# A change to a kernel

A Trainium2 kernel in raw Bass. Each change is traced through the code before it is run; then its result is given, and at the end why.

## The inputs

The reference program's inputs, by name, type and shape:

~~~text
x: float32 [6250, 96]
src: int32 [100000]
dst: int32 [100000]
edge_attr_96: float32 [100000, 96]
L0_gnn_W_edge: float32 [96, 96]
L0_gnn_b_edge: float32 [96]
L0_gnn_eps: float32 []
L0_gnn_W1: float32 [96, 96]
L0_gnn_b1: float32 [96]
L0_gnn_W2: float32 [96, 96]
L0_gnn_b2: float32 [96]
L1_gnn_W_sd: float32 [96, 96]
L1_gnn_b_sd: float32 [96]
L1_gnn_W_ds: float32 [96, 96]
L1_gnn_b_ds: float32 [96]
~~~

## The kernel

This version passes the check below. Parts that the changes do not touch are left out, as marked.

~~~python
from contextlib import ExitStack
import concourse.bass as bass
from concourse import mybir
F32, F16, I32 = mybir.dt.float32, mybir.dt.float16, mybir.dt.int32
ALU, ACT, AX = mybir.AluOpType, mybir.ActivationFunctionType, mybir.AxisListType
N, E, D = 6250, 100000, 96
P = 128
B = 125
NB = N // B
HT = 8
CH = -(-E // (2 * HT * P))
TILES = 2 * HT * CH
TC = -(-TILES // P)
TT = TC * P
W = 32
ACCW = N + W + 6
# ... lines 17 to 19 left out
GW = G * NB
# ... lines 21 to 32 left out
def norm_buffers(sb, tag):
    return [sb(f"{tag}_{n}", [B, NB, w], F32) for n, w in (("stats", 6), ("mv", 2), ("var", 1), ("inv", 1), ("off", 1), ("tmp", 1))]
def statistics(nc, dve, link, norm, X, k, b0, nb, s_sq):
    stats, mv, var = norm[:3]
    for b in range(b0, b0 + nb):
        last = nc.vector.bn_stats(stats[:, b, :], X[:, b, :])
# ... lines 39 to 56 left out
def apply_norm(nc, act, norm, X, k, b0, nb, s_nm, s_ap):
    act.wait_ge(s_nm, k + 1)
    for b in range(b0, b0 + nb):
        last = nc.scalar.activation(X[:, b, :], X[:, b, :], ACT.Identity, bias=norm[4][:, b, :], scale=norm[3][:, b, :])
    last.then_inc(s_ap, 1)
def gnn(nc, x, xT, dst_t, near, dst_et, src_et, src_gather, eaT, weT, w1T, b1, w2T, eps, wsdT, wdsT, bsd, bds, out):
# ... lines 63 to 68 left out
    def sem(name):
        return whole.enter_context(nc.semaphore(name))
    with whole:
        sb = sb_in(whole)
        carrier = {e: sem(f"carrier_{e}") for e in ("pool", "dve")}
        acc = sb("acc", [P, max(ACCW, NB * 2 * D)], F32)
        X = sb("X", [B, NB, D], F32)
        rounds = sb("rounds", [1, 2], I32)
        nidx = sb("nidx", [P, GC], I32)
        thr = sb("thr", [P, 2, GC], F32)
        mask = sb("mask", [P, GC], F32)
        tile_f = sb("tile_f", [P, 2, GC], F32)
        tile_i = sb("tile_i", [P, 2, GC], I32)
        ruler = sb("ruler", [P, 2, P], F32)
        ones = sb("ones", [P, P], F32)
        rnf = sb("rnf", [1, 2], F32)
        rni = sb("rni", [1, 2], I32)
        iota16 = sb("iota16", [P, B], F16)
        keytab = sb("keytab", [P, GW], F16)
        ident = sb("ident", [P, P], F32)
        ident16 = sb("ident16", [P, P], F16)
        odeg = sb("odeg", [B, NB], F32)
        ideg = sb("ideg", [B, NB], F32)
        scl = sb("scl", [B, 2, NB], F32)
        coef = sb("coef", [B, 2, NB], F32)
        bias = [sb(f"bias{k}", [B, D], F32) for k in range(2)]
        layer0 = ExitStack()
        sb = sb_in(layer0)
        dloc = sb("dloc", [P, TILES], F32)
        hi_et = sb("hi_et", [P, TILES], F16)
        lo_et = sb("lo_et", [P, TILES], F16)
        iotaw = sb("iotaw", [P, W], F32)
        first = sb("first", [1, TILES], I32)
        di = sb("di", [P, TT], I32)
        qi = sb("qi", [P, TILES], I32)
        wide = sb("wide", [P, 4, P], F32)
        cols = sb("cols", [P, 2 * TC], F32)
        row = sb("row", [P, 2 * TC, P], F32)
        up_i = sb("up_i", [P, TT], I32)
        up = sb("up", [P, TT], F32)
        down = sb("down", [P, TT], F32)
# ... lines 110 to 115 stand in the diff
        s_we, s_one = sem("s_we"), sem("s_one")
        X_BLOCKS = 10
        s_x2 = [sem(f"s_x2{b}") for b in range(0, NB, X_BLOCKS)]
        ea_in = [sem(f"ea_in{h}") for h in range(2)]
        idx_in = [sem(f"idx_in{h}") for h in range(2)]
        xg_in = [sem(f"xg_in{k}") for k in range(4)]
        def load_sources(sp, h, i):
            sp.dma_start(idx[h][:, :], src_gather[bass.ds(i * 2 + h, 1), :, :].rearrange("a p t -> (a p) t")).then_inc(idx_in[h], 16)
        def load_attributes(sp, h, i):
            sp.dma_start(ea[h][0:D, :], eaT[:, bass.ds(i * (2 * HT * P) + h * HT * P, HT * P)]).then_inc(ea_in[h], 16)
        def gather_sources(k):
            h, q = divmod(k, 2)
            for j in range(4):
                nc.gpsimd.indirect_dma_start(out=msg[k][:, j, 0:D], out_offset=None, in_=x[:, :],
                                             in_offset=bass.IndirectOffsetOnAxis(ap=idx[h][:, 4 * q + j:4 * q + j + 1], axis=0)
                                             ).then_inc(xg_in[k], 16)
        tmin = row[:, 0:TC, :].rearrange("p c t -> p (c t)")
        tmax = row[:, TC:2 * TC, :].rearrange("p c t -> p (c t)")
        def high(dve, link, s, q):
            link(nc.vector.tensor_scalar(q, s, 8389.0, None, ALU.mult))
            link(nc.vector.tensor_scalar(q, q, 20, None, ALU.arith_shift_right))
        def rows(dve, link, k0, k1, s_wide, s_row, pr):
            for k in range(k0, k1):
                if k - k0 >= 4:
                    dve.wait_ge(s_row, k - k0 - 3)
                nc.vector.tensor_scalar(wide[:, k % 4, :], ones[:, :], cols[:, k:k + 1], None, ALU.mult).then_inc(s_wide, 1)
            for n, k in enumerate(range(k0, k1, 4)):
                m = min(4, k1 - k)
                dve.wait_ge(s_row, k - k0 + m)
                link(nc.vector.tensor_copy(row[:, k:k + m, :], pr[n][:, 0:m, :]))
        def row_products(pe, k0, k1, s_wide, s_row, pr):
            for k in range(k0, k1):
                pe.wait_ge(s_wide, k - k0 + 1)
                nc.tensor.matmul(pr[(k - k0) // 4][:, (k - k0) % 4, :], wide[:, k % 4, :], ident[:, :],
                                 start=True, stop=True).then_inc(s_row, 1)
        with ExitStack() as scope:
            sb, ps = sb_in(scope), ps_in(scope)
            dei = sb("dei", [P, TILES], I32)
            sei = sb("sei", [P, TILES], I32)
            key_i = sb("key_i", [P, GW], I32)
            epsc = sb("epsc", [D, 1], F32)
            eps1 = sb("eps1", [D, 1], F32)
            pr = [ps(f"pr{i}", [P, 4, P], F32) for i in range(4)]
            s_di, s_dei, s_sei, s_x, s_eps, s_b = sem("s_di"), sem("s_dei"), sem("s_sei"), sem("s_x"), sem("s_eps"), sem("s_b")
            s_const, s_id, s_wide, s_row, s_v, s_e1, s_acc = (sem("s_const"), sem("s_id"), sem("s_wide"), sem("s_row"),
                                                              sem("s_v"), sem("s_e1"), sem("s_acc"))
            block = scope.enter_context(nc.Block())
            @block.sync
            def _(sp):
                for h in range(2):
                    load_sources(sp, h, 0)
# ... lines 167 to 172 stand in the diff
                sp.dma_start(bias[1][:, :], bds.broadcast_to([B, D])).then_inc(s_b, 16)
                for h in range(2):
                    load_attributes(sp, h, 0)
                sp.wait_ge(s_b, 32)
            @block.gpsimd
            def _(pool):
                nc.gpsimd.memset(ident[:, :], 0.0).then_inc(s_id, 1)
                nc.gpsimd.memset(ident16[:, :], 0.0).then_inc(s_id, 1)
                nc.gpsimd.memset(ones[:, :], 1.0).then_inc(s_const, 1)
                pool.wait_ge(s_id, 2)
                for m in (ident, ident16):
                    nc.gpsimd.affine_select(out=m[:, :], in_=m[:, :], compare_op=ALU.not_equal, fill=1.0, base=0,
                                            pattern=[[-1, P]], channel_multiplier=1).then_inc(s_id, 1)
# ... lines 186 to 191 stand in the diff
                    gather_sources(k)
            @block.tensor
            def _(pe):
                pe.wait_ge(s_id, 4)
                row_products(pe, 0, 2 * TC, s_wide, s_row, pr)
            @block.scalar
            def _(act):
                act.wait_ge(s_eps, 16)
                nc.scalar.activation(eps1[:, :], epsc[:, :], ACT.Copy, bias=1.0).then_inc(s_e1, 1)
                act.wait_ge(s_e1, 1)
                act.wait_ge(s_x, 16)
                nc.scalar.activation(acc[0:D, 0:N], acc[0:D, 0:N], ACT.Copy, scale=eps1[:, :]).then_inc(s_acc, 1)
            @block.vector
            def _(dve):
                made = [0]
                def link(ins):
                    made[0] += 1
# ... lines 209 to 215 stand in the diff
                dve.wait_ge(s_const, 1)
                rows(dve, link, 0, 2 * TC, s_wide, s_row, pr)
                dve.wait_ge(s_sei, 16)
                q = qi[:, :]
                high(dve, link, sei[:, :], q)
                nc.vector.tensor_copy(hi_et[:, :], q)
                nc.vector.scalar_tensor_tensor(out=lo_et[:, :], in0=q, scalar=-float(B), in1=sei[:, :], op0=ALU.mult, op1=ALU.add)
                dve.wait_ge(s_dei, 16)
                nc.vector.tensor_tensor(dloc[:, :], dei[:, :], tmin[:, 0:TILES], ALU.subtract)
                nc.vector.tensor_copy(first[:, :], tmin[0:1, 0:TILES])
                dve.wait_ge(s_const, 4)
                nc.vector.tensor_copy(iota16[:, :], up_i[:, 0:B])
                nc.vector.tensor_copy(iotaw[:, :], up_i[:, 0:W])
                nc.vector.tensor_copy(keytab[:, :], key_i[:, :])
                nc.vector.tensor_copy(thr[:, 0, :], thr_i[:, :])
                nc.vector.tensor_scalar(thr[:, 1, :], thr_i[:, :], float(G - 1), None, ALU.add)
                nc.vector.tensor_scalar(mask[:, :], thr_i[:, :], float(N), None, ALU.is_lt)
                nc.vector.tensor_scalar(down[:, :], up_i[:, :], -1.0, float(TT), ALU.mult, ALU.add)
                nc.vector.tensor_scalar(up[:, :], up_i[:, :], 1.0, None, ALU.add)
                link(nc.vector.tensor_tensor(reach[0][0:1, :], tmax[0:1, :], tmin[0:1, :], ALU.subtract))
                nc.vector.tensor_copy(ruler[:, 0, :], down[:, TT - P:TT])
                nc.vector.tensor_copy(ruler[:, 1, :], up[:, 0:P])
                link(nc.vector.tensor_reduce(rnf[:, 0:1], reach[0][0:1, :], AX.X, ALU.max))
                link(nc.vector.tensor_scalar(rni[:, 0:1], rnf[:, 0:1], float(W), None, ALU.add))
# ... lines 240 to 246 stand in the diff
            pm = [bank(ps, f"pm{q}")[:, 0:4 * D].rearrange("p (j f) -> p j f", j=4) for q in range(2)]
            pw = [bank(ps, f"pw{q}")[0:D + 1, 0:4 * W].rearrange("p (j w) -> p j w", j=4) for q in range(2)]
            pd = [bank(ps, f"pd{h}")[0:B, 0:NB] for h in range(2)]
            CREDIT = 2
            prod_done = [sem(f"prod_done{q}") for q in range(2)]
            sum_done = [sem(f"sum_done{q}") for q in range(2)]
            relu_done = [sem(f"relu_done{q}") for q in range(2)]
            hot_done = [sem(f"hot_done{q}") for q in range(2)]
            seg_done = [sem(f"seg_done{q}") for q in range(2)]
            added, s_rnd = sem("added"), sem("s_rnd")
            block = scope.enter_context(nc.Block())
            def count(eng):
                return eng.value_load(rounds[0:1, 0:1], min_val=1, max_val=N)
            def quarter(n, h):
# ... lines 261 to 267 stand in the diff
                        sp.wait_ge(sum_done[1], quarter(n - 1, h))
                        load_sources(sp, h, i)
                        sp.wait_ge(prod_done[1], quarter(n - 1, h))
                        load_attributes(sp, h, i)
                rnds = count(sp)
                with sp.Fori(0, rnds) as r:
                    with sp.Fori(1, CH) as i:
                        step(r, i)
                    with sp.If(sp.snap(rnds - r - 1)):
                        step(sp.snap(r + 1), 0)
            @block.gpsimd
            def _(pool):
                def step(r, i):
                    n = pool.snap(r * CH + i)
                    for h in range(2):
                        hold(pool, carrier["pool"], idx_in[h], n * 16 + 16)
                        for q in range(2):
                            hold(pool, carrier["pool"], seg_done[q], quarter(n - 1, h))
                            gather_sources(2 * h + q)
                rnds = count(pool)
                with pool.Fori(0, rnds) as r:
                    with pool.Fori(1, CH) as i:
                        step(r, i)
                    with pool.If(pool.snap(rnds - r - 1)):
                        step(pool.snap(r + 1), 0)
            @block.tensor
            def _(pe):
                for s in prod_done + seg_done:
                    pe.sem_inc(s, CREDIT)
                pe.wait_ge(s_we, 16)
                pe.wait_ge(s_one, 2)
                with pe.Fori(0, count(pe)) as r:
                    with pe.Fori(0, CH) as i:
                        n = pe.snap(r * CH + i)
                        def products(k):
                            h, q = divmod(k, 2)
                            if q == 0:
                                pe.wait_ge(ea_in[h], n * 16 + 16)
                            for j in range(4):
                                t = 4 * q + j
                                last = nc.tensor.matmul(pm[q][:, j, :], ea[h][:, t * P:(t + 1) * P], we[:, :], start=True, stop=True)
                            last.then_inc(prod_done[q], 1)
                        def segments(k):
                            h, q = divmod(k, 2)
                            pe.wait_ge(relu_done[q], quarter(n, h))
                            pe.wait_ge(hot_done[q], quarter(n, h))
                            for j in range(4):
                                nc.tensor.matmul(pw[q][:, j, :], msg[k][:, j, :], win[q][:, j, :], start=True, stop=True)
                            for j in range(4):
                                last = nc.tensor.matmul(pd[h][:, :], lo1[q][:, j, :], hi1[q][:, j, :],
                                                        start=(q == 0 and j == 0), stop=(q == 1 and j == 3))
                            last.then_inc(seg_done[q], 1)
                        products(0)
                        for k in range(1, 4):
                            products(k)
                            segments(k - 1)
                        segments(3)
            @block.scalar
            def _(act):
                for s in relu_done:
                    act.sem_inc(s, CREDIT)
                with act.Fori(0, count(act)) as r:
                    with act.Fori(0, CH) as i:
                        n = act.snap(r * CH + i)
                        for k in range(4):
                            act.wait_ge(sum_done[k % 2], quarter(n, k // 2))
                            nc.scalar.activation(msg[k][:, :, 0:D], msg[k][:, :, 0:D], ACT.Relu).then_inc(relu_done[k % 2], 1)
            @block.vector
# ... lines 336 to 345 stand in the diff
                    dve.load(regs, first[0:1, bass.ds(i * (2 * HT), 2 * HT)])
                    node = [dve.snap(g, min_val=0, max_val=N) for g in regs]
                    def onehots(k):
                        t0, q = i * (2 * HT) + 4 * k, k % 2
                        for table, ruler, hot, w in ((dloc, iotaw, win, W), (lo_et, iota16, lo1, B), (hi_et, iota16, hi1, NB)):
                            last = nc.vector.tensor_tensor(
                                hot[q][:, :, :], ruler[:, 0:w].unsqueeze(1).broadcast_to([P, 4, w]),
                                table[:, bass.ds(t0, 4)].unsqueeze(2).broadcast_to([P, 4, w]), ALU.is_equal)
                        last.then_inc(hot_done[q], 1)
                    def add_source(k):
                        dve.wait_ge(prod_done[k % 2], quarter(n, k // 2))
                        dve.wait_ge(xg_in[k], n * 64 + 64)
                        nc.vector.tensor_tensor(msg[k][:, :, 0:D], msg[k][:, :, 0:D], pm[k % 2][:, :, :], ALU.add).then_inc(sum_done[k % 2], 1)
                    def accumulate(k):
                        h, q = divmod(k, 2)
                        dve.wait_ge(seg_done[q], quarter(n, h))
                        for j in range(4):
                            a = acc[0:D + 1, bass.ds(node[4 * k + j], W)]
                            nc.vector.tensor_tensor(a, a, pw[q][:, j, :], ALU.add).then_inc(added, 1)
                            hold(dve, carrier["dve"], added, n * 18 + (4 * k + j + 1 + h))
                        if q:
                            nc.vector.tensor_tensor(odeg[:, :], odeg[:, :], pd[h][:, :], ALU.add).then_inc(added, 1)
                            hold(dve, carrier["dve"], added, n * 18 + 9 * (h + 1))
                    onehots(0)
                    add_source(0)
                    for k in range(1, 4):
                        onehots(k)
                        add_source(k)
                        accumulate(k - 1)
                    accumulate(3)
                with dve.Fori(0, count(dve)) as r:
                    EV = 3 + 4 * GC
                    nc.vector.memset(odeg[:, :], 0.0).then_inc(s_rnd, 1)
                    hold(dve, carrier["dve"], s_rnd, r * EV + 1)
                    with dve.Fori(0, GC) as c:
                        steps(r, c)
                        v = r * EV + c * 4
                        for e, (tiles, op, ruler) in enumerate(((tmax, ALU.is_ge, down), (tmin, ALU.is_le, up))):
                            nc.vector.scalar_tensor_tensor(out=reach[e][:, :], in0=tiles, scalar=thr[:, e, bass.ds(c, 1)], in1=ruler[:, :],
                                                           op0=op, op1=ALU.mult).then_inc(s_rnd, 1)
                            dve.wait_ge(s_rnd, v + (2 * e + 2))
                            nc.vector.tensor_reduce(ends[:, e, bass.ds(c, 1)], reach[e][:, :], AX.X, ALU.max).then_inc(s_rnd, 1)
                        hold(dve, carrier["dve"], s_rnd, v + 5)
                    done = [4 * GC + 1]
                    def link(ins):
                        done[0] += 1
                        ins.then_inc(s_rnd, 1)
                        dve.wait_ge(s_rnd, r * EV + done[0])
                    with dve.Fori(GC, CH) as i:
                        steps(r, i)
                    link(nc.vector.tensor_scalar(dloc[:, :], dloc[:, :], float(W), None, ALU.subtract))
                    nc.vector.tensor_scalar(first[:, :], first[:, :], float(W), float(N), ALU.add, ALU.min).then_inc(s_rnd, 1)
                    done[0] += 1
                    hold(dve, carrier["dve"], s_rnd, r * EV + done[0])
                    assert done[0] == EV, (done, EV)
        with ExitStack() as scope:
            ps = ps_in(scope)
            pdeg = bank(ps, "pdeg")
            t_v, t_deg, t_sq, t_din = sem("t_v"), sem("t_deg"), sem("t_sq"), sem("t_din")
            deg_rows = layer0.enter_context(nc.sbuf_tensor("deg_rows", [NB, B], F32))
            dg = layer0.enter_context(nc.sbuf_tensor("dg", [B, 2, NB], F32))
            dmax = layer0.enter_context(nc.sbuf_tensor("dmax", [B, 2, NB], F32))
            droot = layer0.enter_context(nc.sbuf_tensor("droot", [B, 2, NB], F32))
            dtmp = layer0.enter_context(nc.sbuf_tensor("dtmp", [B, 2, NB], F32))
            block = scope.enter_context(nc.Block())
# ... lines 411 to 419 stand in the diff
                nc.tensor.transpose(pdeg[0:B, 0:NB], deg_rows[:, :], ident[0:NB, 0:NB]).then_inc(t_deg, 1)
            @block.scalar
            def _(act):
                act.wait_ge(t_sq, 1)
                nc.scalar.activation(droot[:, :, :], dmax[:, :, :], ACT.Sqrt).then_inc(t_sq, 1)
            @block.vector
            def _(dve):
                made = [0]
                def link(ins):
                    made[0] += 1
                    ins.then_inc(t_v, 1)
                    dve.wait_ge(t_v, made[0])
                link(nc.vector.tensor_scalar(tile_f[:, 0, :], ends[:, 0, :], -1.0, float(TT), ALU.mult, ALU.add))
                link(nc.vector.tensor_scalar(tile_f[:, 0, :], tile_f[:, 0, :], float(TT - 1), None, ALU.min))
                link(nc.vector.tensor_scalar(tile_f[:, 1, :], ends[:, 1, :], -1.0, 0.0, ALU.add, ALU.max))
                for e in range(2):
                    nc.vector.tensor_copy(tile_i[:, e, :], tile_f[:, e, :])
                dve.wait_ge(t_deg, 1)
                link(nc.vector.tensor_copy(ideg[:, :], pdeg[0:B, 0:NB]))
                for k, deg in enumerate((odeg, ideg)):
                    link(nc.vector.tensor_scalar(dg[:, k, :], deg[:, :], 1.0, None, ALU.min))
                    link(nc.vector.tensor_scalar(dmax[:, k, :], deg[:, :], 1.0, None, ALU.max))
                dve.sem_inc(t_sq, 1)
                dve.wait_ge(t_sq, 2)
                link(nc.vector.reciprocal(droot[:, :, :], droot[:, :, :]))
                link(nc.vector.tensor_tensor(dtmp[:, :, :], droot[:, :, :], droot[:, :, :], ALU.mult))
                link(nc.vector.tensor_tensor(dtmp[:, :, :], dtmp[:, :, :], dmax[:, :, :], ALU.mult))
                link(nc.vector.tensor_scalar(dtmp[:, :, :], dtmp[:, :, :], -0.5, 1.5, ALU.mult, ALU.add))
                link(nc.vector.tensor_tensor(droot[:, :, :], droot[:, :, :], dtmp[:, :, :], ALU.mult))
                link(nc.vector.scalar_tensor_tensor(out=scl[:, :, :], in0=droot[:, :, :], scalar=SCALE, in1=dg[:, :, :],
                                                    op0=ALU.mult, op1=ALU.mult))
                link(nc.vector.tensor_scalar(coef[:, :, :], scl[:, :, :], 0.5 / SCALE / SCALE, None, ALU.mult))
                link(nc.vector.tensor_tensor(bias[0][:, :], bias[0][:, :], bias[1][:, :], ALU.add))
                link(nc.vector.tensor_scalar(bias[0][:, :], bias[0][:, :], 0.5, None, ALU.mult))
        layer0.close()
        edges = whole.enter_context(nc.sbuf_tensor("edges", [P, GC, 2, P], I32))
        near_in = sem("near_in")
        def gather_near(pool):
            for c in range(GC):
                nc.gpsimd.indirect_dma_start(out=edges[:, c, :, :].rearrange("p d e -> p (d e)"), out_offset=None, in_=near[:, :],
                                             in_offset=bass.IndirectOffsetOnAxis(ap=nidx[:, c:c + 1], axis=0)).then_inc(near_in, 16)
        yz = [whole.enter_context(nc.sbuf_tensor(f"yz{k}", [B, NB, 2 * D], F16)) for k in range(2)]
        chunks = [(c, min(4, NB - c)) for c in range(0, NB, 4)]
        with ExitStack() as scope:
            sb, ps = sb_in(scope), ps_in(scope)
            w1 = sb("w1", [D, D], F32)
            b1c = sb("b1c", [D, 1], F32)
            w2 = sb("w2", [D + 1, D], F32)
            CW = 4 * B
            h1 = [sb(f"h1{k}", [D + 1, CW], F32) for k in range(2)]
            norm = norm_buffers(sb, "m")
            wp = sb("wp", [D, 2, D], F32)
            xt = [sb(f"xt{k}", [D, CW], F32) for k in range(2)]
            ts = [sb(f"ts{k}", [B, 2, 4, D], F32) for k in range(4)]
            tile_dst = sb("tile_dst", [P, 2, GC, P], I32)
            hits = sb("hits", [P, GC, P], F32)
            edge = sb("edge", [P, 2, GC], F32)
            reach = sb("reach", [P, 1], F32)
            reach_w = sb("reach_w", [P, P], F32)
            ph_bank = bank(ps, "ph")
            ph = ph_bank[0:D, 0:CW]
            po = [bank(ps, f"po{k}")[0:B, :].rearrange("p (j f) -> p j f", j=4) for k in range(2)]
            pxt = bank(ps, "pxt")[0:D, 0:CW]
            pp = [ps(f"pp{k}", [P, 2, 512], F32)[0:B, :, 0:4 * D].rearrange("p a (j d f) -> p a j d f", j=2, d=2) for k in range(2)]
            s_w, s_h, s_hr, s_o, s_oa, s_v3, s_on, s_hi, s_lo = (sem("m_w"), sem("m_h"), sem("m_hr"), sem("m_o"), sem("m_oa"),
                                                                 sem("m_v"), sem("m_on"), sem("m_hi"), sem("m_lo"))
            s_sq, s_sr, s_nm, s_ap = sem("m_sq"), sem("m_sr"), sem("m_nm"), sem("m_ap")
# ... lines 487 to 493 stand in the diff
                sp.dma_start(w1[:, :], w1T).then_inc(s_w, 16)
                sp.dma_start(w2[:, :], w2T).then_inc(s_w, 16)
# ... lines 496 to 501 stand in the diff
                for e in range(2):
                    for c in range(GC):
                        nc.gpsimd.indirect_dma_start(out=tile_dst[:, e, c, :], out_offset=None, in_=dst_t[:, :],
                                                     in_offset=bass.IndirectOffsetOnAxis(ap=tile_i[:, e, c:c + 1], axis=0)).then_inc(t_in[e], 16)
                pool.wait_ge(t_near, 1)
                gather_near(pool)
                for k, (b0, nb) in enumerate(chunks):
                    pool.wait_ge(s_t, k + 1)
                    xb = X[:, b0:b0 + nb, :]
                    nc.gpsimd.tensor_tensor(xb, xb, bias[0][:, :].unsqueeze(1).broadcast_to([B, nb, D]), ALU.add)
                    for d in range(2):
                        pool.wait_ge(s_hi, 2 * k + d + 1)
                        nc.gpsimd.tensor_tensor(yz[d][:, b0:b0 + nb, D:2 * D], ts[k % 4][:, d, 0:nb, :], yz[d][:, b0:b0 + nb, 0:D],
                                                ALU.subtract).then_inc(s_lo, 1)
            @block.tensor
            def _(pe):
                pe.wait_ge(s_w, 80)
                pe.wait_ge(s_on, 2)
                def up_product(k):
                    b0, nb = chunks[k]
                    if k >= 1:
                        pe.wait_ge(s_hr, k)
                    nc.tensor.matmul(ph[:, 0:nb * B], w1[:, :], acc[0:D, b0 * B:(b0 + nb) * B], start=True, stop=True).then_inc(s_h, 1)
                def down_product(k):
                    pe.wait_ge(s_hr, k + 1)
                    if k >= 2:
                        pe.wait_ge(s_oa, k - 1)
                    for j in range(chunks[k][1]):
                        last = nc.tensor.matmul(po[k % 2][:, j, 0:D], h1[k % 2][:, j * B:(j + 1) * B], w2[:, :], start=True, stop=True)
                    last.then_inc(s_o, 1)
                def turn(k):
                    b0, nb = chunks[k]
                    pe.wait_ge(s_ap, k + 1)
                    if k >= 1:
                        pe.wait_ge(s_xt, k)
                    for j in range(nb):
                        last = nc.tensor.transpose(pxt[:, j * B:(j + 1) * B], X[:, b0 + j, :], ident[0:B, 0:B])
                    last.then_inc(s_t, 1)
                def project(k):
                    pe.wait_ge(s_xt, k + 1)
# ... lines 542 to 563 left out
            def _(act):
# ... lines 565 to 570 left out
                    nc.scalar.activation(h1[k % 2][0:D, 0:nb * B], ph[:, 0:nb * B], ACT.Relu, bias=b1c[:, :]).then_inc(s_hr, 1)
                def keep_turned(k):
                    nb = chunks[k][1]
                    act.wait_ge(s_t, k + 1)
                    if k >= 2:
                        act.wait_ge(s_pp, k - 1)
                    nc.scalar.activation(xt[k % 2][:, 0:nb * B], pxt[:, 0:nb * B], ACT.Copy).then_inc(s_xt, 1)
                def high_halves(k):
                    b0, nb = chunks[k]
                    for d in range(2):
                        act.wait_ge(s_ts, 2 * k + d + 1)
                        nc.scalar.activation(yz[d][:, b0:b0 + nb, 0:D], ts[k % 4][:, d, 0:nb, :], ACT.Copy).then_inc(s_hi, 1)
                up_relu(0)
                up_relu(1)
                for k, (b0, nb) in enumerate(chunks):
                    if k >= 2:
                        keep_turned(k - 2)
                    root(nc, act, norm, k, b0, nb, s_sq, s_sr)
                    if k + 2 <= last_k:
                        up_relu(k + 2)
                    if k >= 3:
                        high_halves(k - 3)
                    apply_norm(nc, act, norm, X, k, b0, nb, s_nm, s_ap)
                keep_turned(last_k - 1)
                high_halves(last_k - 2)
                keep_turned(last_k)
                high_halves(last_k - 1)
                high_halves(last_k)
            @block.vector
            def _(dve):
                made = [0]
                def link(ins):
                    made[0] += 1
                    ins.then_inc(s_v3, 1)
                    dve.wait_ge(s_v3, made[0])
                def scaled(k):
                    b0, nb = chunks[k]
                    dve.wait_ge(s_pp, k + 1)
                    if k >= 4:
                        dve.wait_ge(s_lo, 2 * (k - 3))
                    for d in range(2):
# ... lines 612 to 623 stand in the diff
                    link(nc.vector.tensor_tensor(edge[:, 1, :], tile_f[:, 1, :], edge[:, 1, :], ALU.add))
                    link(nc.vector.tensor_copy(nidx[:, :], edge[:, 0, :]))
                    link(nc.vector.tensor_scalar(nidx[:, :], nidx[:, :], STEP.bit_length() - 1, None, ALU.arith_shift_right))
                    link(nc.vector.tensor_scalar(nidx[:, :], nidx[:, :], float(NEAR - 1), None, ALU.min))
                    dve.sem_inc(t_near, 1)
                    link(nc.vector.scalar_tensor_tensor(out=edge[:, 1, :], in0=nidx[:, :], scalar=-float(STEP), in1=edge[:, 1, :],
                                                        op0=ALU.mult, op1=ALU.add))
                    link(nc.vector.tensor_tensor(edge[:, 1, :], edge[:, 1, :], mask[:, :], ALU.mult))
                    link(nc.vector.tensor_reduce(reach[:, :], edge[:, 1, :], AX.X, ALU.max))
                    nc.vector.tensor_scalar(reach_w[:, :], ones[:, :], reach[:, :], None, ALU.mult).then_inc(t_reach, 1)
                for k in range(2):
                    nc.vector.memset(h1[k][D:D + 1, :], 1.0).then_inc(s_on, 1)
                for k, (b0, nb) in enumerate(chunks):
                    dve.wait_ge(s_o, k + 1)
                    dve.wait_ge(s_x2[(b0 + nb - 1) // X_BLOCKS], 16)
                    xb = X[:, b0:b0 + nb, :]
                    nc.vector.tensor_tensor(xb, xb, po[k % 2][:, 0:nb, 0:D], ALU.add).then_inc(s_oa, 1)
                    dve.wait_ge(s_oa, k + 1)
# ... lines 642 to 649 stand in the diff
                link(nc.vector.tensor_scalar(rni[:, 1:2], rnf[:, 1:2], float(P - 1), float(P), ALU.add, ALU.max))
                link(nc.vector.tensor_scalar(rounds[:, 1:2], rni[:, 1:2], P.bit_length() - 1, None, ALU.arith_shift_right))
                for k in range(last_k - 2, last_k + 1):
                    scaled(k)
        z, y = yz
        agg = acc[0:B, 0:NB * 2 * D].rearrange("p (b f) -> p b f", b=NB)
        RING = 5
        LEAD = 3
        START = 64
        with ExitStack() as scope:
            sb, ps = sb_in(scope), ps_in(scope)
            T = [sb(f"T{k}", [B, NB, SW], F16) for k in range(2)]
            qn = sb("qn", [P, GC, P], I32)
            keyf = sb("keyf", [P, GC, P], F32)
            lof = sb("lof", [P, GC, P], F32)
            keyt = sb("keyt", [P, GC * P], F16)
            lot = sb("lot", [P, GC * P], F16)
            keys = [sb(f"keys{k}", [P, 2 * PAIRS], F16) for k in range(2)]
            los = [sb(f"los{k}", [P, 2 * PAIRS], F16) for k in range(2)]
            yst = [sb(f"yst{k}", [B, 2, 2 * D], F16) for k in range(2)]
            KO = [sb(f"KO{k}", [P, 2, GW], F16) for k in range(RING)]
            LO = [sb(f"LO{k}", [P, 2, B], F16) for k in range(RING)]
            TX = [sb(f"TX{k}", [B, 2, 2, B], F16) for k in range(2)]
            pt_bank = [bank(ps, f"pt{k}") for k in range(2)]
            pt = [b[0:B, 0:2 * GW].rearrange("p (g n) -> p g n", g=2) for b in pt_bank]
            px = [bank(ps, f"px{k}", F16)[0:B, 0:4 * P].rearrange("p (b h s) -> p b h s", b=2, h=2) for k in range(2)]
            pg = [bank(ps, f"pg{k}") for k in range(2)]
            pl_both = ps("pl", [P, 2, 512], F32)
            pl = [pl_both[:, k, :] for k in range(2)]
            pa = pl_both[0:B, :, 0:2 * D]
            cz = sb("cz", [B, 2, 2 * D], F32)
            g_zero = sem("g_zero")
            g_v = sem("g_v")
            keyed = sem("keyed")
            flipped = sem("flipped")
            tabled = sem("tabled")
            staged = sem("staged")
            y_in = sem("y_in")
            hot = sem("hot")
            pool_hot = sem("pool_hot")
            built = sem("built")
# ... lines 691 to 699 left out
            turns = [(b[:, 0:512].rearrange("p (c e) -> p c e", e=P), c, min(4, GC - c), d)
                     for d, banks in enumerate(((pt_bank[0], pt_bank[1], pg[0]), (pl[0], pl[1], pg[1])))
# ... lines 702 to 804 left out
            def _(act):
# ... lines 806 to 808 left out
                with act.Fori(0, count(act)) as r:
                    for n, (b, c0, m, d) in enumerate(turns):
# ... lines 811 to 813 left out
                    def step(b, u, k):
# ... lines 815 to 818 left out
                        for p in range(PAIRS):
# ... lines 820 to 823 left out
                            if b is not None:
                                act.wait_ge(built, done(b_at + p))
                                nc.scalar.activation(T[k][:, :, 2 * G * p:2 * G * (p + 1)].rearrange("s h (g d) -> s g h d", g=2),
                                                     pt[p % 2][:, :, :].rearrange("s g (h d) -> s g h d", h=NB), ACT.Copy).then_inc(kept, 1)
# ... lines 828 to 833 left out
            def _(dve):
# ... lines 835 to 837 left out
                with dve.Fori(0, count(dve)) as r:
# ... lines 839 to 848 left out
                    link(nc.vector.scalar_tensor_tensor(out=keyf[:, :, :], in0=keyf[:, :, :], scalar=float(NB), in1=qn[:, :, :],
# ... lines 850 to 867 left out
                    def step(b, u, k):
# ... lines 869 to 891 left out
                        if u is not None:
# ... lines 893 to 896 left out
                            for part in range(2):
                                for blk in range(2):
                                    a = X[:, bass.ds(u * 2 + blk, 1), :].rearrange("p b f -> p (b f)")
                                    last = nc.vector.scalar_tensor_tensor(out=a, in0=cz[:, blk, part * D:(part + 1) * D], scalar=coef[:, 1, bass.ds(u * 2 + blk, 1)],
                                                                          in1=a, op0=ALU.mult, op1=ALU.add)
                                if part == 0:
# ... lines 903 to 907 left out
        with ExitStack() as scope:
            sb, ps = sb_in(scope), ps_in(scope)
            wide_chunks = [(c, min(8, NB - c)) for c in range(0, NB, 8)]
# ... lines 911 to 915 left out
            def _(sp):
                ob = out.rearrange("(b p) f -> p b f", p=B)
                for k, (b0, nb) in enumerate(wide_chunks):
                    sp.wait_ge(f_ap, k + 1)
                    sp.dma_start(ob[:, b0:b0 + nb, :], X[:, b0:b0 + nb, :]).then_inc(f_out, 16)
# ... lines 921 to 927 left out
            def _(act):
                for k, (b0, nb) in enumerate(wide_chunks):
                    root(nc, act, norm, k, b0, nb, f_sq, f_sr)
                    apply_norm(nc, act, norm, X, k, b0, nb, f_nm, f_ap)
            @block.vector
            def _(dve):
# ... lines 934 to 938 left out
                for k, (b0, nb) in enumerate(wide_chunks):
                    dve.wait_ge(f_h, k + 1)
                    for b in range(b0, b0 + nb):
                        last = nc.vector.scalar_tensor_tensor(out=X[:, b, :], in0=agg[:, b, 0:D], scalar=coef[:, 0, b:b + 1],
                                                              in1=X[:, b, :], op0=ALU.mult, op1=ALU.add)
                    last.then_inc(f_a, 1)
                    dve.wait_ge(f_a, k + 1)
                    statistics(nc, dve, link, norm, X, k, b0, nb, f_sq)
# ... lines 947 to 950 left out
def kernel(x, src, dst, edge_attr_96, L0_gnn_W_edge, L0_gnn_b_edge, L0_gnn_eps, L0_gnn_W1, L0_gnn_b1, L0_gnn_W2, L0_gnn_b2,
# ... lines 952 to 966 left out
    ea = np.zeros((D, TILES * P), np.float32)
    ea[:, :E] = np.asarray(edge_attr_96).T
    arrays = {
# ... lines 970 to 975 left out
        "eaT": ea,
        "weT": with_bias(L0_gnn_W_edge, L0_gnn_b_edge),
# ... lines 978 to 992 left out
~~~

## The check

Each version is built for the chip and then run in the instruction-level simulator with its race detector on. The run must end, and the outputs must be finite and agree with the reference within bounds. A version can fail by a data race, a semaphore race, a deadlock, NaN or inf, wrong values, a read of memory that it has not written, or a refusal by the build. The simulator fills memory that was never written with NaN and refuses most reads of bytes that still belong to an earlier tile.

## Change 1, to the kernel above

~~~diff
--- before.py
+++ after.py
@@ -110,6 +110,7 @@
         reach = [sb(f"reach{k}", [P, TT], F32) for k in range(2)]
         thr_i = sb("thr_i", [P, GC], I32)
         ends = sb("ends", [P, 2, GC], F32)
+        we = sb("we", [D + 1, D], F32)
         ea = [sb(f"ea{h}", [D + 1, HT * P], F32) for h in range(2)]
         idx = [sb(f"idx{h}", [P, HT], I32) for h in range(2)]
         msg = [sb(f"msg{k}", [P, 4, D + 1], F32) for k in range(4)]
@@ -167,6 +168,7 @@
                 sp.dma_start(di[:, :].rearrange("p (c e) -> p c e", c=TC), dst_t.rearrange("(c p) e -> p c e", p=P)).then_inc(s_di, 16)
                 sp.dma_start(sei[:, :], src_et).then_inc(s_sei, 16)
                 sp.dma_start(dei[:, :], dst_et).then_inc(s_dei, 16)
+                sp.dma_start(we[:, :], weT).then_inc(s_we, 16)
                 sp.dma_start(epsc[:, :], eps.broadcast_to([D, 1])).then_inc(s_eps, 16)
                 sp.dma_start(acc[0:D, 0:N], xT).then_inc(s_x, 16)
                 sp.dma_start(bias[0][:, :], bsd.broadcast_to([B, D])).then_inc(s_b, 16)
@@ -186,6 +188,8 @@
                 nc.gpsimd.iota(up_i[:, :], pattern=[[1, TT]], base=0, channel_multiplier=0).then_inc(s_const, 1)
                 nc.gpsimd.iota(thr_i[:, :], pattern=[[G * P, GC]], base=0, channel_multiplier=G).then_inc(s_const, 1)
                 nc.gpsimd.iota(key_i[:, :], pattern=[[1, NB], [NB, G]], base=1, channel_multiplier=0).then_inc(s_const, 1)
+                pool.wait_ge(s_const, 4)
+                nc.gpsimd.memset(acc[D:D + 1, 0:ACCW], 0.0)
                 for k in range(4):
                     if k % 2 == 0:
                         pool.wait_ge(idx_in[k // 2], 16)
@@ -209,7 +213,10 @@
                     ins.then_inc(s_v, 1)
                     dve.wait_ge(s_v, made[0])
                 nc.vector.memset(acc[0:D, N:ACCW], 0.0)
-                nc.vector.memset(acc[D:D + 1, 0:ACCW], 0.0)
+                for h in range(2):
+                    nc.vector.memset(ea[h][D:D + 1, :], 1.0).then_inc(s_one, 1)
+                for k in range(4):
+                    nc.vector.memset(msg[k][:, :, D:D + 1], 1.0)
                 dve.wait_ge(s_di, 16)
                 for k, op in enumerate((ALU.min, ALU.max)):
                     link(nc.vector.tensor_reduce(cols[:, k * TC:(k + 1) * TC], di[:, :].rearrange("p (c e) -> p c e", c=TC), AX.X, op))
@@ -240,7 +247,6 @@
                 link(nc.vector.tensor_scalar(rounds[:, 0:1], rni[:, 0:1], W.bit_length() - 1, None, ALU.arith_shift_right))
         with ExitStack() as scope:
             sb, ps = sb_in(scope), ps_in(scope)
-            we = sb("we", [D + 1, D], F32)
             win = [sb(f"win{q}", [P, 4, W], F32) for q in range(2)]
             lo1 = [sb(f"lo1{q}", [P, 4, B], F16) for q in range(2)]
             hi1 = [sb(f"hi1{q}", [P, 4, NB], F16) for q in range(2)]
@@ -261,7 +267,6 @@
                 return n * 2 + (h + 1 + CREDIT)
             @block.sync
             def _(sp):
-                sp.dma_start(we[:, :], weT).then_inc(s_we, 16)
                 def step(r, i):
                     n = sp.snap(r * CH + i)
                     for h in range(2):
@@ -336,10 +341,6 @@
             def _(dve):
                 for s in sum_done + hot_done:
                     dve.sem_inc(s, CREDIT)
-                for h in range(2):
-                    nc.vector.memset(ea[h][D:D + 1, :], 1.0).then_inc(s_one, 1)
-                for k in range(4):
-                    nc.vector.memset(msg[k][:, :, D:D + 1], 1.0)
                 regs = [dve.alloc_register(f"first_node{k}") for k in range(2 * HT)]
                 def steps(r, i):
                     n = dve.snap(r * CH + i)
@@ -411,9 +412,6 @@
             @block.sync
             def _(sp):
                 sp.dma_start(deg_rows[:, :], acc[D:D + 1, 0:N].rearrange("o (b p) -> o b p", p=B)).then_inc(t_din, 16)
-                xb = x.rearrange("(b p) f -> p b f", p=B)
-                for b in range(0, NB, X_BLOCKS):
-                    sp.dma_start(X[:, b:b + X_BLOCKS, :], xb[:, b:b + X_BLOCKS, :]).then_inc(s_x2[b // X_BLOCKS], 16)
             @block.tensor
             def _(pe):
                 pe.wait_ge(t_din, 16)
@@ -487,7 +485,7 @@
             s_t, s_xt, s_pp, s_ts = sem("m_t"), sem("m_xt"), sem("m_pp"), sem("m_ts")
             t_in, t_near, t_reach, t_row = [sem(f"t_in{e}") for e in range(2)], sem("t_near"), sem("t_reach"), sem("t_row")
             last_k = len(chunks) - 1
-            SEARCH = 5
+            SEARCH = 4
             block = scope.enter_context(nc.Block())
             @block.sync
             def _(sp):
@@ -496,6 +494,9 @@
                 sp.dma_start(b1c[:, :], b1).then_inc(s_w, 16)
                 sp.dma_start(wp[:, 0, :], wdsT).then_inc(s_w, 16)
                 sp.dma_start(wp[:, 1, :], wsdT).then_inc(s_w, 16)
+                xb = x.rearrange("(b p) f -> p b f", p=B)
+                for b in range(0, NB, X_BLOCKS):
+                    sp.dma_start(X[:, b:b + X_BLOCKS, :], xb[:, b:b + X_BLOCKS, :]).then_inc(s_x2[b // X_BLOCKS], 16)
                 sp.wait_ge(s_w, 80)
             @block.gpsimd
             def _(pool):
@@ -612,12 +613,14 @@
                         nc.vector.tensor_tensor(ts[k % 4][:, d, 0:nb, :].rearrange("p (a j) f -> p a j f", j=2), pp[k % 2][:, 0:nb // 2, :, d, :],
                                                 scl[:, d, b0:b0 + nb].rearrange("p (a j) -> p a j", j=2).unsqueeze(3).broadcast_to([B, nb // 2, 2, D]),
                                                 ALU.mult).then_inc(s_ts, 1)
-                def search():
-                    for e, op in enumerate((ALU.is_ge, ALU.is_le)):
+                def search(part):
+                    if part < 2:
+                        e, op = part, (ALU.is_ge, ALU.is_le)[part]
                         dve.wait_ge(t_in[e], 16 * GC)
                         link(nc.vector.tensor_tensor(hits[:, :, :], tile_dst[:, e, :, :], thr[:, e, :].unsqueeze(2).broadcast_to([P, GC, P]), op))
                         link(nc.vector.tensor_tensor(hits[:, :, :], hits[:, :, :], ruler[:, e, :].unsqueeze(1).broadcast_to([P, GC, P]), ALU.mult))
                         link(nc.vector.tensor_reduce(edge[:, e, :], hits[:, :, :], AX.X, ALU.max))
+                        return
                     link(nc.vector.tensor_scalar(tile_f[:, :, :], tile_f[:, :, :], float(P), None, ALU.mult))
                     link(nc.vector.scalar_tensor_tensor(out=edge[:, 0, :], in0=tile_f[:, 0, :], scalar=float(P), in1=edge[:, 0, :],
                                                         op0=ALU.add, op1=ALU.subtract))
@@ -642,8 +645,8 @@
                     statistics(nc, dve, link, norm, X, k, b0, nb, s_sq)
                     if k >= 3:
                         scaled(k - 3)
-                    if k == SEARCH:
-                        search()
+                    if SEARCH <= k < SEARCH + 3:
+                        search(k - SEARCH)
                     inverse_root(nc, dve, link, norm, k, b0, nb, s_sr, s_nm)
                 dve.wait_ge(t_row, 1)
                 link(nc.vector.tensor_reduce(rnf[:, 1:2], ph_bank[0:1, 0:P], AX.X, ALU.max))
~~~

### Trace

1. Hunks in order.
- `we` [97, 96] F32 moves from the second scope to layer0 (384 bytes per partition).
- The `weT` DMA with `s_we` moves to the first block's SP queue.
- Pool gains `pool.wait_ge(s_const, 4)` and a memset of `acc[D:D+1, 0:ACCW]`.
- DVE loses that memset and gains the `ea` ones (`s_one`) and the `msg` ones.
- The second block loses `we`, its DMA and those memsets.
- The degree block loses the ten-block-wide X loads (`s_x2`), and the MLP block's SP gains them.
- `SEARCH` goes from 5 to 4, and `search()` becomes three parts called at k = 4, 5, 6.

2. `we`. Is the read ordered after the write under its new lifetime? The only reader is `products`, which runs after `pe.wait_ge(s_we, 16)`. One DMA adds 16, and `s_we` is created outside both scopes. Layer0 closes only after the degree block, so the bytes last through the edge loop. Space grows by 384 bytes in the first scope; in the second the buffer merely changes owner. G is left out, so no total can be formed.

3. Pool wait. `s_const` gets 1 from the `ones` memset and 1 from each of three iotas, so it reaches 4. All four stand ahead of the wait on Pool, and none depends on a later Pool instruction. The wait is met.

4. Pool memset of acc row 96. At the same time SP writes `acc[0:D, 0:N]`, ACT rescales that region, and DVE clears `acc[0:D, N:ACCW]`. All those are partitions 0-95, so nothing overlaps partition 96. The operand starts at partition 96, lies in SBUF, and a memset is a listed Pool operation.

5. The first reader of row 96 is now another engine: DVE's `a = acc[0:D + 1, ...]` in `accumulate(0)`. The memset has no increment. Is anything between them? Nothing by semaphore: Pool's later `xg_in` increments belong to DMAs, and by the Trainium skill's GPSIMD page, consecutive Pool instructions do not hold the eight cores together. What stands between is the end of the first `nc.Block()`. The printed kernel has another hand-over across such a boundary: in the MLP block, Pool's `nc.gpsimd.tensor_tensor(xb, xb, bias...)` has no increment of its own, the last `s_lo` increments are awaited by no printed DVE line, and DVE reads and writes X in the next block. On the printed lines that Pool-to-DVE hand-over looks like the same kind, with less work behind it. Here the memset is further followed by two `idx_in` waits and sixteen gathers before the block ends. The boundary likely orders row 96 before `accumulate`. The later DMA of `acc[D:D+1, 0:N]` to `deg_rows` comes a further block later.

6. `ea` ones. SP's `load_attributes` writes `ea[h][0:D, :]`; the memset writes row D = 96. These are disjoint partitions. The two memsets raise `s_one` to 2, and PE's `pe.wait_ge(s_one, 2)` precedes the first matmul. `s_one` lives outside the blocks, so the early increment is kept. Later `load_attributes` calls never touch row 96, so one memset serves every round.

7. `msg` ones. Gathers write `msg[k][:, j, 0:D]`; the memset writes column 96 alone. They may run together on different bytes. PE reads all 97 columns only in `segments`, after `relu_done`, which follows ACT, which follows `sum_done` from DVE. DVE has meanwhile run dozens of `link` waits after the memsets. The ReLU and `add_source` stay in `0:D`, so the ones survive.

8. Does a removed line in the second block carry a wait away? The removed DVE and SP lines contain no wait. The `sem_inc` credits for `sum_done` and `hot_done` remain, and SP now begins with `count(sp)`.

9. X loads. Previously five DMAs of ten node blocks began in the degree block; now they follow the five weight DMAs of the MLP block. `s_w` still totals 80. First touch of X: `dve.wait_ge(s_x2[(b0 + nb - 1) // X_BLOCKS], 16)`. For k=0, blocks 0..3 wait `s_x2[0]`. For k=2, blocks 8..11 wait `s_x2[1]`, with `s_x2[0]` met at k=0. For k=7, blocks 28..31 wait `s_x2[3]`, and index 2 was met at k=5 (20..23). For k=12, blocks 48..49 wait `s_x2[4]`. Every piece is covered.

10. Other X users in that block: statistics and `apply_norm` follow the DVE add, PE's `turn` waits `s_ap`, and Pool's add waits `s_t`. The degree block's printed lines use no X. SP need not wait for the loads itself, because DVE waits all five semaphores before the block ends.

11. Split search. Part 0 at k=4 fills `edge[:, 0, :]`, part 1 at k=5 fills `edge[:, 1, :]`, and part 2 at k=6 reads both. `hits` is reused only by DVE, each use closed by a `link`. The static counter `made` follows emission order, so interleaved `statistics` and `inverse_root` links keep their values. Between parts nothing printed writes `edge` or `tile_f`. There are 13 chunks (last_k = 12), so all three parts are reached.

12. Does the delay of `t_near` close a cycle? Pool blocks at `pool.wait_ge(t_near, 1)` before its chunk loop, so `s_lo` is 0 until part 2. DVE runs `scaled(k - 3)` ahead of `search` in the same trip. At k=4, 5 and 6 that is `scaled(1)`, `scaled(2)`, `scaled(3)`, none of which passes `if k >= 4`. Part 2 at k=6 raises `t_near`. At k=7, `scaled(4)` waits `s_lo >= 2`. Pool then issues `gather_near`, finds `s_t >= 1` and `s_hi >= 1, 2` (ACT's `high_halves(0)` at k=3), and raises `s_lo` to 2. One trip later for part 2 would have deadlocked; k=6 is exactly early enough.

13. ACT at k=6: `high_halves(3)` waits `s_ts` 8, raised by `scaled(3)`, ahead of part 2. `root(6)` waits on statistics, also ahead. No ACT result is needed inside part 2. Its `t_in` waits depend on Pool gathers issued before `t_near`.

14. `t_reach` is raised at k=6 in place of k=5. PE's wait for it lies in lines left out. The result is read from `ph_bank`, which `up_product` uses for all chunks, and DVE reads it only after the loop under `t_row`.

15. No fault follows from the printed lines. The riskiest new access is the un-incremented Pool memset of acc row 96 read by DVE, closed by the `nc.Block()` boundary; next is the `t_near` timing, closed by `if k >= 4` against part 2 at k=6. The forecast is that the version passes.

Verdict before the run: it passes the check (chance of passing: 88 in 100).

### Result

The version passed the check.

## Why change 1 passed

A near version failed with a data race:

~~~text
RaceCondition: Serialization hazard (Pool instruction with Q7 core 6 writing SBUF partitions 96-111 then Pool instruction with Q7 core 0 writing SBUF partitions 96-111): the earlier instruction is Pool instruction #13 and engine Pool is only synchronized with Pool instructions through #6 when the current instruction issues; two Q7 cores both reading, or both writing, the same 16 SBUF partitions at the same time can corrupt data and hang the Pool engine (seen on trn2 hardware). Make the Pool engine wait for the earlier instruction's completion before it issues the current one.
Earlier instruction:
[cut]
~~~

From that version to this one:

~~~diff
--- before.py
+++ after.py
@@ -189,8 +189,6 @@
                 nc.gpsimd.iota(thr_i[:, :], pattern=[[G * P, GC]], base=0, channel_multiplier=G).then_inc(s_const, 1)
                 nc.gpsimd.iota(key_i[:, :], pattern=[[1, NB], [NB, G]], base=1, channel_multiplier=0).then_inc(s_const, 1)
-                for h in range(2):
-                    nc.gpsimd.memset(ea[h][D:D + 1, :], 1.0).then_inc(s_one, 1)
-                for k in range(4):
-                    nc.gpsimd.memset(msg[k][:, :, D:D + 1], 1.0)
+                pool.wait_ge(s_const, 4)
+                nc.gpsimd.memset(acc[D:D + 1, 0:ACCW], 0.0)
                 for k in range(4):
                     if k % 2 == 0:
@@ -216,5 +214,8 @@
                     dve.wait_ge(s_v, made[0])
                 nc.vector.memset(acc[0:D, N:ACCW], 0.0)
-                nc.vector.memset(acc[D:D + 1, 0:ACCW], 0.0)
+                for h in range(2):
+                    nc.vector.memset(ea[h][D:D + 1, :], 1.0).then_inc(s_one, 1)
+                for k in range(4):
+                    nc.vector.memset(msg[k][:, :, D:D + 1], 1.0)
                 dve.wait_ge(s_di, 16)
                 for k, op in enumerate((ALU.min, ALU.max)):
~~~

The easiest break is on Pool itself. The three iotas write all 128 partitions, so core 6 writes 96-111. `nc.gpsimd.memset(acc[D:D + 1, 0:ACCW], 0.0)` starts at partition 96, and cores are counted from an operand's start, so core 0 writes that same group. Program order does not hold one core behind another.

The new `pool.wait_ge(s_const, 4)` does: the `ones` memset and the three iotas give one each, so 4 needs the last iota complete. The affine_selects come earlier on the same queue; that the wait covers them is inferred from the message's "synchronized with Pool instructions through #6", which counts a prefix.

The near version put `nc.gpsimd.memset(ea[h][D:D + 1, :], 1.0)` straight after the iotas, with no wait. Its message names core 6 then core 0, both writing 96-111. The earlier instruction's text is cut; it is likely the last iota. This version waits first, puts one such start-96 memset, of `acc` row 96, on Pool and moves the `ea` and `msg` ones to DVE, which also removes a start-0 Pool memset of `msg` following a start-96 one.

The rule comes from the message; the Trainium skill's GPSIMD page supports it for stale reads between cores.

On a chip. No chip run of this version is shown, and a pass in the simulator leaves that open.

The trace in hindsight. The forecast was right, but the trace did not name the main risk. Step 3 only shows the wait "is met", not that it separates core 6 from core 0; step 4 clears the memset against SP, ACT and DVE, not earlier Pool writes; step 5 cites the unordered cores but turns to DVE's read.

Step 7 is false in one count: "dozens of `link` waits" are 12 in the printed block (2 reduces, 4 row copies, 2 in `high`, 4 for reach and rounds).

The counts of steps 11 to 13 hold: `scaled(4)` at k=7 needs `s_lo` 2, and part 2 runs at k=6. Step 13 is wrong to give part 2 `t_in` waits: those stand in parts 0 and 1 alone, ahead of the `return`. Step 5's block boundary was inferred from another hand-over; the pass settles it for the simulator. Step 14 rested on left-out PE lines, step 2 left the space total open; the run settles both there.

To carry over. When a Pool compute instruction on a tile starting at a nonzero partition is added after full-height Pool writes, map each operand's cores from its own start partition, and look for a wait on the earlier instruction's completion wherever two cores share 16 partitions.
